# Deformable convolution, selective state-space scan and top-two expert layer

A Trainium2 kernel in Tile, and a series of changes to it. Each change is traced through the code, then its result is given.

`images` normalises each image and writes to DRAM a table of pixel neighbourhoods and one record of indices and corner weights per pixel. The main loop then runs 32 blocks per trip, and each block scans 16 positions of 8 batches as 16 steps of 12 slots. In a step, GpSimd and VectorE multiply the state (`ht`, `ud`) by the decay `et` into `mt` and `md`, TensorE forms the new input in `up` and `ud` and contracts the product into `yp`, and VectorE adds input and product back into the state. The generators `conv`, `project` and `behind` prepare later blocks and finish the last one between these slots, sharing three PSUM banks through `take` and `free`. Semaphores are derived from the accesses to each tile in the order in which the code issues them, so the place of a call in the slot sequence decides which value a reader gets.

## The inputs

The reference program's inputs, by name, type and shape:

~~~text
x: float32 [8, 128, 64, 64]
L0_conv_w_off: float32 [27, 128, 3, 3]
L0_conv_b_off: float32 [27]
L0_conv_weight: float32 [128, 128, 3, 3]
L0_conv_bias: float32 [128]
L1_attn_W_in: float32 [128, 512]
L1_attn_W_delta: float32 [256, 256]
L1_attn_W_B: float32 [256, 256]
L1_attn_W_C: float32 [256, 256]
L1_attn_W_out: float32 [256, 128]
L1_attn_A: float32 [256, 256]
L1_attn_D: float32 [256]
L1_ffn_router_w: float32 [128, 8]
L1_ffn_router_b: float32 [8]
L1_ffn_expert_w: float32 [8, 128, 128]
L1_ffn_expert_b: float32 [8, 128]
~~~

## The kernel

This version passes the check below.

~~~python
from contextlib import ExitStack
import concourse.bass as bass
import concourse.tile as tile
from concourse import mybir
from concourse._compat import with_exitstack
from concourse.masks import make_identity
FP = mybir.dt.float32
BF = mybir.dt.bfloat16
I32 = mybir.dt.int32
AF = mybir.ActivationFunctionType
ALU = mybir.AluOpType
AX = mybir.AxisListType
P = 128
IMG = 64
NPIX = IMG * IMG
NT = NPIX // P
TAPS = 9
PADW = IMG + 2
CELLS = IMG + 1
NCELL = CELLS * CELLS
DIN = 256
NH = 2
NEXP = 8
QI = 8
BL = 16
CH = 2
NCH = BL // CH
CT = CH * QI
GD = 14
NG = 19
GCOL = 20 * CT
RROW = GD * GCOL
KR = 9 * GD
NP = QI // 2
QP = 3
REC = 5 * TAPS
BODY = 32
NBLOCK = NPIX // BL
NSLOT = 12
LAG = 3
CONV_AT = 76
LOADS = 52
@with_exitstack
def kernel_body(
    ctx: ExitStack,
    tc: tile.TileContext,
    x: bass.AP,
    w_off: bass.AP,
    b_off: bass.AP,
    w_conv: bass.AP,
    b_conv: bass.AP,
    w_in: bass.AP,
    w_delta: bass.AP,
    w_b: bass.AP,
    w_c: bass.AP,
    w_out: bass.AP,
    a_t: bass.AP,
    router_w: bass.AP,
    router_b: bass.AP,
    expert_w: bass.AP,
    expert_b: bass.AP,
    out: bass.AP,
):
    nc = tc.nc
    NB = x.shape[0]
    const = ctx.enter_context(tc.tile_pool(name="const", bufs=1))
    dram = ctx.enter_context(
        tc.tile_pool(name="dram", bufs=1, space=bass.MemoryType.DRAM)
    )
    ident = const.tile([P, P], FP, name="ident")
    make_identity(nc, ident)
    ones1 = const.tile([1, P], FP, name="ones1")
    nc.gpsimd.memset(ones1, 1.0)
    rank = const.tile([P, NEXP], FP, name="rank")
    nc.gpsimd.iota(
        rank, pattern=[[-1, NEXP]], base=NEXP,
        channel_multiplier=0, allow_small_or_imprecise_dtypes=True,
    )
    wconv_sb = const.tile([P, TAPS, P], FP, name="wconv_sb")
    nc.scalar.dma_start(out=wconv_sb, in_=w_conv)
    win_sb = const.tile([P, 2 * DIN], FP, name="win_sb")
    nc.sync.dma_start(out=win_sb, in_=w_in)
    wdelta_sb = const.tile([P, 2, 19 * GD + 32], FP, name="wdelta_sb")
    nc.vector.memset(wdelta_sb, 0.0)
    nc.scalar.dma_start(
        out=wdelta_sb[:, :, :DIN], in_=w_delta.rearrange("(k p) d -> p k d", p=P)
    )
    wb_sb = const.tile([P, 2, DIN], FP, name="wb_sb")
    nc.sync.dma_start(out=wb_sb, in_=w_b.rearrange("(k p) n -> p k n", p=P))
    wc_sb = const.tile([P, 2, DIN], FP, name="wc_sb")
    nc.scalar.dma_start(out=wc_sb, in_=w_c.rearrange("(k p) n -> p k n", p=P))
    wout_sb = const.tile([P, 2, P], FP, name="wout_sb")
    nc.sync.dma_start(out=wout_sb, in_=w_out.rearrange("(k p) c -> p k c", p=P))
    rw_sb = const.tile([P, NEXP], FP, name="rw_sb")
    nc.sync.dma_start(out=rw_sb, in_=router_w)
    ew_sb = const.tile([P, NEXP * P], FP, name="ew_sb")
    nc.scalar.dma_start(
        out=ew_sb.rearrange("p (e c) -> p e c", e=NEXP),
        in_=expert_w.rearrange("e d c -> d e c"),
    )
    eb_sb = const.tile([NEXP, P], FP, name="eb_sb")
    nc.sync.dma_start(out=eb_sb, in_=expert_b)
    bconv_sb = const.tile([1, P], FP, name="bconv_sb")
    nc.sync.dma_start(out=bconv_sb, in_=b_conv.unsqueeze(0))
    rb_sb = const.tile([P, NEXP], FP, name="rb_sb")
    nc.sync.dma_start(out=rb_sb, in_=router_b.partition_broadcast(P))
    alhs = const.tile([P, NG, DIN], BF, name="alhs")
    nc.vector.memset(alhs, 0.0)
    table = dram.tile([NB * NCELL, 4 * P], FP, name="table")
    xl = dram.tile([NB, P, NPIX + 2 * BL], FP, name="xl")
    recs = dram.tile([NB, NPIX + 2 * BL, REC], FP, name="recs")
    adr = dram.tile([DIN, 3, DIN], BF, name="adr")
    pr = [dram.tile([3, 3, NP, 2, 2, BL, DIN], BF, name=f"pr{k}") for k in range(2)]
    rz = [
        dram.tile([GD, 9 * NCH * RROW + GCOL], BF, name=f"rz{k}") for k in range(2)
    ]
    def prepare():
        with tc.tile_pool(name="pre", bufs=1) as pre, tc.tile_pool(
            name="preps", bufs=2, space=bass.MemoryType.PSUM
        ) as pps:
            a_sb = pre.tile([P, NH, DIN], FP, name="a_sb")
            nc.sync.dma_start(out=a_sb, in_=a_t.rearrange("(h p) d -> p h d", p=P))
            at = pre.tile([P, 2, DIN], FP, name="at")
            for k in range(2):
                tp = pps.tile([P, 512], FP, name="tp")
                for h in range(NH):
                    nc.tensor.transpose(
                        tp[:, P * h : P * h + P], a_sb[:, h, P * k : P * k + P], ident
                    )
                nc.scalar.copy(at[:, k, :], tp[:, :DIN])
            ap = pre.tile([P, 2, 3, DIN], BF, name="ap")
            for j in range(3):
                nc.vector.tensor_copy(ap[:, :, j, :], at)
                if j < 2:
                    nc.vector.tensor_sub(at, at, ap[:, :, j, :])
            for k in range(2):
                nc.sync.dma_start(out=adr[P * k : P * k + P], in_=ap[:, k])
            full = GD * (NG - 1)
            body = adr[:full].rearrange("(g q) i n -> q g i n", q=GD)
            for i in range(3):
                for j in range(3):
                    r0 = 3 * i + j
                    nc.sync.dma_start(
                        out=alhs[r0 : KR : 9, : NG - 1, :], in_=body[:, :, i, :]
                    )
                    nc.scalar.dma_start(
                        out=alhs[r0 : 9 * (DIN - full) : 9, NG - 1, :],
                        in_=adr[full:, i, :],
                    )
            zr = pre.tile([GD * 8, 9 * RROW + GCOL // 8], BF, name="zr")
            nc.vector.memset(zr, 0.0)
            for k in range(2):
                nc.sync.dma_start(
                    out=rz[k].rearrange("q (r x) -> (q r) x", r=8), in_=zr
                )
            zf = pre.tile([P, 512], FP, name="zf")
            nc.vector.memset(zf, 0.0)
            for b in range(NB):
                nc.sync.dma_start(out=xl[b, :, NPIX:], in_=zf[:, : 2 * BL])
                nc.scalar.dma_start(out=recs[b, NPIX:, :], in_=zf[: 2 * BL, :REC])
            tab = table.rearrange("(b y x) (q c) -> b y x q c", x=CELLS, y=CELLS, q=4)
            for b in range(NB):
                for q in range(4):
                    dy, dx = divmod(q, 2)
                    nc.sync.dma_start(
                        out=tab[b, dy * IMG, :, q, :], in_=zf[:CELLS, :P]
                    )
                    nc.scalar.dma_start(
                        out=tab[b, :, dx * IMG, q, :], in_=zf[:CELLS, :P]
                    )
    def rstd_of(pool, var, shape, eps, name):
        s = pool.tile(shape, FP, name=f"{name}_s")
        nc.vector.tensor_scalar(s, var, eps, None, ALU.add)
        nc.scalar.activation(s, s, AF.Sqrt)
        r = pool.tile(shape, FP, name=f"{name}_r")
        nc.vector.reciprocal(r, s)
        return r
    def images():
        with ExitStack() as es:
            one = es.enter_context(tc.tile_pool(name="one", bufs=1))
            big = es.enter_context(tc.tile_pool(name="big", bufs=1))
            small = es.enter_context(tc.tile_pool(name="small", bufs=1))
            vp = es.enter_context(tc.tile_pool(name="vp", bufs=3))
            ps = es.enter_context(
                tc.tile_pool(name="ps", bufs=2, space=bass.MemoryType.PSUM)
            )
            gavg = one.tile([P, P], FP, name="gavg")
            nc.gpsimd.memset(gavg, 0.25)
            nc.gpsimd.affine_select(
                out=gavg, in_=gavg, compare_op=ALU.is_ge, fill=0.0, base=0,
                pattern=[[-4, 32], [0, 4]], channel_multiplier=1,
            )
            nc.gpsimd.affine_select(
                out=gavg, in_=gavg, compare_op=ALU.is_ge, fill=0.0, base=3,
                pattern=[[4, 32], [0, 4]], channel_multiplier=-1,
            )
            basey = one.tile([P, NT, 3, 3], FP, name="basey")
            basex = one.tile([P, NT, 3, 3], FP, name="basex")
            for r in range(2):
                rows = slice(64 * r, 64 * r + 64)
                nc.gpsimd.iota(
                    basey[rows], pattern=[[2, NT], [1, 3], [0, 3]], base=r - 1,
                    channel_multiplier=0, allow_small_or_imprecise_dtypes=True,
                )
                nc.gpsimd.iota(
                    basex[rows], pattern=[[0, NT], [0, 3], [1, 3]], base=-1,
                    channel_multiplier=1, allow_small_or_imprecise_dtypes=True,
                )
            woff_sb = one.tile([P, TAPS, 27], FP, name="woff_sb")
            nc.sync.dma_start(out=woff_sb, in_=w_off)
            boff_sb = one.tile([27, 1], FP, name="boff_sb")
            nc.sync.dma_start(out=boff_sb, in_=b_off.unsqueeze(1))
            first = one.tile([P, 1], FP, name="first")
            nc.vector.memset(first, float(CELLS + 1))
            with tc.For_i(0, NB, 1) as b:
                image(b, big, small, vp, ps, gavg, basey, basex, woff_sb, boff_sb, first)
    def image(b, big, small, vp, ps, gavg, basey, basex, woff_sb, boff_sb, first):
        xb = big.tile([P, NPIX], FP, name="xb")
        src = x[bass.ds(b, 1)].rearrange("o c n -> c (o n)")
        stats = small.tile([P, 8, 6], FP, name="stats")
        for i in range(8):
            cols = slice(512 * i, 512 * i + 512)
            (nc.sync if i % 2 == 0 else nc.scalar).dma_start(
                out=xb[:, cols], in_=src[:, cols]
            )
            nc.vector.bn_stats(stats[:, i, :], xb[:, cols])
        nc.scalar.dma_start(
            out=xl[bass.ds(b, 1), :, :NPIX].rearrange("o c n -> c (o n)"), in_=xb
        )
        mv = small.tile([P, 2], FP, name="mv")
        nc.vector.bn_aggr(mv, stats.rearrange("p a b -> p (a b)"))
        gm_ps = ps.tile([P, 512], FP, tag="pa", name="gm_ps")
        nc.tensor.matmul(gm_ps[:, 0:1], gavg, mv[:, 0:1], start=True, stop=True)
        gmean = small.tile([P, 1], FP, name="gmean")
        nc.vector.tensor_copy(gmean, gm_ps[:, 0:1])
        dev = small.tile([P, 1], FP, name="dev")
        nc.vector.tensor_sub(dev, mv[:, 0:1], gmean)
        var2 = small.tile([P, 1], FP, name="var2")
        nc.vector.scalar_tensor_tensor(var2, dev, dev, mv[:, 1:2], ALU.mult, ALU.add)
        gv_ps = ps.tile([P, 512], FP, tag="pb", name="gv_ps")
        nc.tensor.matmul(gv_ps[:, 0:1], gavg, var2, start=True, stop=True)
        grstd = rstd_of(small, gv_ps[:, 0:1], [P, 1], 1e-5, "g")
        xpad = big.tile([P, PADW, PADW], FP, name="xpad")
        nc.gpsimd.memset(xpad[:, 0, :], 0.0)
        nc.gpsimd.memset(xpad[:, PADW - 1, :], 0.0)
        nc.gpsimd.memset(xpad[:, 1 : PADW - 1, 0], 0.0)
        nc.gpsimd.memset(xpad[:, 1 : PADW - 1, PADW - 1], 0.0)
        xn = big.tile([P, NPIX], FP, name="xn")
        for i in range(4):
            cols = slice(1024 * i, 1024 * i + 1024)
            nc.vector.tensor_scalar(
                xn[:, cols], xb[:, cols], gmean, grstd, ALU.subtract, ALU.mult
            )
            nc.gpsimd.tensor_copy(
                xpad[:, 1 + 16 * i : 17 + 16 * i, 1 : 1 + IMG],
                xn[:, cols].rearrange("p (y x) -> p y x", x=IMG),
            )
        tab = table.rearrange("(b y x) (q c) -> b y x q c", x=CELLS, y=CELLS, q=4)
        xtok = big.tile([P, NT, P], FP, name="xtok")
        for i in range(NT // 4):
            tp = ps.tile([P, 4, P], FP, tag="pa", name="tp")
            for k in range(4):
                t = 4 * i + k
                nc.tensor.transpose(tp[:, k, :], xn[:, P * t : P * t + P], ident)
            if i % 2 == 0:
                nc.scalar.copy(xtok[:, 4 * i : 4 * i + 4, :], tp)
            else:
                nc.vector.tensor_copy(xtok[:, 4 * i : 4 * i + 4, :], tp)
            for q in range(4):
                dy, dx = divmod(q, 2)
                for r in range(2):
                    y0 = 8 * i + r - dy + 1
                    (nc.sync if r == 0 else nc.scalar).dma_start(
                        out=tab[
                            bass.ds(b, 1), y0 : y0 + 7 : 2, 1 - dx : 1 - dx + IMG, q, :
                        ].rearrange("o y x c -> x (o y) c"),
                        in_=xtok[64 * r : 64 * r + 64, 4 * i : 4 * i + 4, :],
                    )
        om = big.tile([P, NT, 27], FP, name="om")
        for i in range(NT // 4):
            op = ps.tile([P, 512], FP, tag="pb", name="op")
            for tap in range(TAPS):
                kh, kw = divmod(tap, 3)
                nc.tensor.matmul(
                    op[:27, :],
                    woff_sb[:, tap, :],
                    xpad[:, 8 * i + kh : 8 * i + kh + 8, kw : kw + IMG],
                    start=(tap == 0),
                    stop=(tap == TAPS - 1),
                )
            om_t = vp.tile([27, 512], FP, name="om_t")
            nc.vector.tensor_scalar(om_t, op[:27, :], boff_sb, None, ALU.add)
            omp = ps.tile([P, 4, 27], FP, tag="pa", name="omp")
            for k in range(4):
                nc.tensor.transpose(
                    omp[:, k, :], om_t[:, P * k : P * k + P], ident[:27, :27]
                )
            nc.scalar.copy(om[:, 4 * i : 4 * i + 4, :], omp)
        def tmp(name):
            return small.tile([P, NT, TAPS], FP, name=name)
        def cell(base, lo, name):
            pos = tmp(f"pos{name}")
            nc.vector.tensor_tensor(
                pos, om[:, :, lo : lo + TAPS],
                base.rearrange("p t a b -> p t (a b)"), ALU.add,
            )
            nc.vector.tensor_scalar(pos, pos, -1.0, float(IMG), ALU.max, ALU.min)
            whole = small.tile([P, NT, TAPS], I32, name=f"whole{name}")
            nc.vector.tensor_copy(whole, pos)
            low = tmp(f"low{name}")
            nc.vector.tensor_copy(low, whole)
            over = tmp(f"over{name}")
            nc.vector.tensor_tensor(over, low, pos, ALU.is_gt)
            nc.vector.tensor_sub(low, low, over)
            nc.vector.tensor_scalar(low, low, float(IMG - 1), None, ALU.min)
            nc.vector.tensor_sub(pos, pos, low)
            return low, pos
        ylow, wy = cell(basey, 0, "y")
        xlow, wx = cell(basex, TAPS, "x")
        idxf = tmp("idxf")
        nc.vector.tensor_scalar(idxf, ylow, float(CELLS), first, ALU.mult, ALU.add)
        nc.vector.tensor_add(idxf, idxf, xlow)
        rec = small.tile([P, NT, REC], FP, name="rec")
        nc.vector.tensor_copy(rec.bitcast(I32)[:, :, :TAPS], idxf)
        nc.vector.tensor_scalar(first, first, float(NCELL), None, ALU.add)
        msk = tmp("msk")
        nc.scalar.activation(msk, om[:, :, 18:27], AF.Exp, scale=-1.0)
        nc.vector.tensor_scalar(msk, msk, 1.0, None, ALU.add)
        nc.vector.reciprocal(msk, msk)
        wq = rec[:, :, TAPS:].rearrange("p t (k q) -> p t k q", q=4)
        cy, cx = tmp("cy"), tmp("cx")
        nc.vector.tensor_scalar(cy, wy, -1.0, 1.0, ALU.mult, ALU.add)
        nc.vector.tensor_scalar(cx, wx, -1.0, 1.0, ALU.mult, ALU.add)
        nc.vector.tensor_mul(cy, cy, msk)
        nc.vector.tensor_mul(wy, wy, msk)
        nc.vector.tensor_mul(wq[:, :, :, 0], cy, cx)
        nc.vector.tensor_mul(wq[:, :, :, 1], cy, wx)
        nc.vector.tensor_mul(wq[:, :, :, 2], wy, cx)
        nc.vector.tensor_mul(wq[:, :, :, 3], wy, wx)
        nc.sync.dma_start(
            out=recs[bass.ds(b, 1), :NPIX, :].rearrange("o (t p) x -> p (o t) x", p=P),
            in_=rec,
        )
    prepare()
    images()
    fix = ctx.enter_context(tc.tile_pool(name="fix", bufs=1))
    one = ctx.enter_context(tc.tile_pool(name="wk1", bufs=1))
    two = ctx.enter_context(tc.tile_pool(name="wk2", bufs=2))
    psf = ctx.enter_context(
        tc.tile_pool(name="psf", bufs=1, space=bass.MemoryType.PSUM)
    )
    def several(n, shape, dt, name):
        return [fix.tile(shape, dt, name=f"{name}{k}") for k in range(n)]
    et = several(2, [P, CH, QI, NH, DIN], FP, "et")
    mt = several(4, [P, 2, NH, DIN], FP, "mt")
    md = fix.tile([P, 2, NH, DIN], FP, name="md")
    ht = several(QP, [P, 2, NH, DIN], FP, "ht")
    rt = several(2, [KR, RROW], BF, "rt")
    uu = several(2, [P, 2, 2, CH, DIN], BF, "uu")
    zc = several(2, [P, NH * QI * CH + 2, 32], FP, "zc")
    ctt = several(2, [P, NH, P], FP, "ctt")
    dlt = several(2, [P, DIN], FP, "dlt")
    szt = several(2, [P, DIN], FP, "szt")
    qt = several(2, [P, 1], FP, "qt")
    ttt = several(4, [P, P], FP, "ttt")
    tnt = fix.tile([P, P], FP, name="tnt")
    ud = psf.tile([P, 2, NH, DIN], FP, name="ud")
    up = psf.tile([P, 2, NH, DIN], FP, name="up")
    yp = psf.tile([P, 512], FP, name="yp")
    banks = [psf.tile([P, 512], FP, name=f"bank{k}") for k in range(3)]
    for k in range(2):
        nc.vector.memset(uu[k], 0.0)
        nc.gpsimd.memset(zc[k], 0.0)
    held = [None]
    def take():
        while held[0] is not None:
            yield 1
        held[0] = banks.pop(0)
        return held[0]
    def free():
        banks.append(held[0])
        held[0] = None
    class Work:
        def __init__(self):
            self.threads = []
        def add(self, gen, at=0):
            self.threads.append([gen, at])
        def step(self, slot):
            for t in list(self.threads):
                if t[1] <= slot:
                    n = next(t[0], None)
                    if n is None:
                        self.threads.remove(t)
                    else:
                        t[1] = slot + n
        def shift(self, n):
            for t in self.threads:
                t[1] -= n
    def parts(ps_in, dst):
        nc.scalar.copy(dst(0), ps_in)
        yield LAG
        nc.vector.tensor_sub(ps_in, ps_in, dst(0))
        yield 2
        nc.scalar.copy(dst(1), ps_in)
        yield LAG
        nc.vector.tensor_sub(dst(2), ps_in, dst(1))
    def norm(pool, src, dst, name):
        st = pool.tile([P, 6], FP, name=f"{name}_st")
        nc.vector.bn_stats(st, src)
        yield 1
        mv = pool.tile([P, 2], FP, name=f"{name}_mv")
        nc.vector.bn_aggr(mv, st)
        v = pool.tile([P, 1], FP, name=f"{name}_v")
        nc.vector.tensor_scalar(v, mv[:, 1:2], 1e-5, None, ALU.add)
        yield 1
        r = pool.tile([P, 1], FP, name=f"{name}_r")
        nc.vector.tensor_scalar(
            r.bitcast(I32), v.bitcast(I32), 1, None, ALU.logical_shift_right
        )
        nc.vector.tensor_scalar(
            r.bitcast(I32), r.bitcast(I32), -1.0, float(0x5F3759DF), ALU.mult, ALU.add
        )
        u = pool.tile([P, 1], FP, name=f"{name}_u")
        f = 1.0
        for _ in range(3):
            yield 1
            nc.vector.tensor_scalar(u, v, r, r, ALU.mult, ALU.mult)
            nc.vector.tensor_scalar(r, u, -3.0 / (f * f), r, ALU.add, ALU.mult)
            f = -f * f * f / 2
        yield 1
        nc.vector.tensor_scalar(r, r, f, None, ALU.mult)
        nc.vector.tensor_scalar(u, mv[:, 0:1], r, -1.0, ALU.mult, ALU.mult)
        yield 2
        nc.scalar.activation(dst, src, AF.Identity, bias=u, scale=r)
        yield 3
    def halves(ps_out, pairs):
        n = len(pairs)
        for i, (lhs, rhs) in enumerate(pairs):
            nc.tensor.matmul(ps_out, lhs, rhs, start=(i == 0), stop=(i == n - 1))
            if i == n - 1 or i % 2 == 1 or ps_out.free_size() > P:
                yield 1
    def conv(b0, l0, kt):
        rec = two.tile([P, REC], FP, name="rec")
        for b in range(QI):
            nc.sync.dma_start(
                out=rec[BL * b : BL * b + BL],
                in_=recs[b0 + b, bass.ds(l0, BL), :],
            )
        xt = one.tile([P, QI, BL], FP, name="xt")
        nc.sync.dma_start(
            out=xt,
            in_=xl[b0 : b0 + QI, :, bass.ds(l0, BL)].rearrange("b c l -> c b l"),
        )
        yield LOADS
        vt = one.tile([P, TAPS + 1, P], FP, tag="bulk", name="vt")
        gs, ws = {}, {}
        def gather(j):
            g = two.tile([P, 4 * P], FP, name="g", bufs=4)
            nc.gpsimd.indirect_dma_start(
                out=g,
                out_offset=None,
                in_=table,
                in_offset=bass.IndirectOffsetOnAxis(
                    ap=rec.bitcast(I32)[:, j : j + 1], axis=0
                ),
            )
            gs[j] = g
        for j in range(2):
            gather(j)
            yield 4
        for j in range(TAPS):
            if j + 2 < TAPS:
                gather(j + 2)
                yield 1
            g = gs.pop(j)
            w = two.tile([P, 4 * P], FP, name="w")
            for q in range(4):
                c0 = TAPS + 4 * j + q
                nc.scalar.activation(
                    w[:, P * q : P * q + P], g[:, P * q : P * q + P], AF.Copy,
                    scale=rec[:, c0 : c0 + 1],
                )
                yield 1
            yield 1
            wk = yield from take()
            for q in range(4):
                nc.tensor.matmul(
                    wk[:, :P], w[:, P * q : P * q + P], ident,
                    start=(q == 0), stop=(q == 3),
                )
                if q == 1:
                    yield 1
            nc.scalar.copy(vt[:, j, :], wk[:, :P])
            free()
            yield 1
        wk = yield from take()
        yield from halves(
            wk[:, :P],
            [(xt.rearrange("p b l -> p (b l)"), ident), (ones1, bconv_sb)]
            + [(vt[:, tap, :], wconv_sb[:, tap, :]) for tap in range(TAPS)],
        )
        nc.scalar.copy(ttt[kt], wk[:, :P])
        free()
        yield 4
        tn = one.tile([P, P], FP, name="tn")
        yield from norm(one, ttt[kt], tn, "t")
        wk = yield from take()
        nc.tensor.transpose(wk[:, :P], tn, ident)
        nc.scalar.copy(tnt, wk[:, :P])
        free()
    def project(k):
        wk = yield from take()
        nc.tensor.matmul(wk[:, :DIN], tnt, win_sb[:, :DIN], start=True, stop=True)
        yield 1
        nc.tensor.matmul(wk[:, DIN:], tnt, win_sb[:, DIN:], start=True, stop=True)
        xs = one.tile([P, DIN], FP, name="xs")
        nc.scalar.copy(xs, wk[:, :DIN])
        yield 1
        nc.scalar.activation(wk[:, :DIN], wk[:, DIN:], AF.Tanh, scale=0.5)
        yield 1
        z = one.tile([P, DIN], FP, name="z")
        nc.scalar.mul(z, wk[:, DIN:], 0.5)
        yield LAG
        nc.vector.scalar_tensor_tensor(
            szt[k], wk[:, :DIN], 1.0, z, ALU.add, ALU.mult
        )
        free()
        yield 1
        wk = yield from take()
        for h in range(2):
            nc.tensor.matmul(
                wk[:, P * h : P * h + P], win_sb[:, P * h : P * h + P], tnt,
                start=True, stop=True,
            )
            yield 1
        xst = one.tile([P, 2, P], FP, name="xst")
        nc.scalar.copy(xst, wk[:, :DIN].rearrange("p (a b) -> p a b", a=2))
        free()
        yield 3
        wk = yield from take()
        yield from halves(
            wk[:, :DIN], [(xst[:, h, :], wdelta_sb[:, h, :DIN]) for h in range(2)]
        )
        nc.scalar.copy(dlt[k], wk[:, :DIN])
        yield 1
        dpt = one.tile([P, 3, DIN], BF, name="dpt")
        yield from parts(wk[:, :DIN], lambda j: dpt[:, j, :])
        free()
        for p in range(NP):
            for i in range(3):
                nc.sync.dma_start(
                    out=pr[k].rearrange("i j p w b l n -> i p w (b l) j n")[i, p, 1],
                    in_=dpt[32 * p : 32 * p + 32],
                )
        yield 1
        dst = one.tile([P, 3, NCH, 5, CT], BF, name="dst")
        xlb = xst.rearrange("p h (b l) -> p h l b", b=QI)
        for g0 in range(0, 5, 2):
            n = min(2, 5 - g0)
            wk = yield from take()
            for gg in range(n):
                for h in range(2):
                    for a in range(4):
                        d0 = GD * min(5 * a + g0 + gg, 19)
                        nc.tensor.matmul(
                            wk[32 * a : 32 * a + 32, P * gg : P * gg + P],
                            wdelta_sb[:, h, d0 : d0 + 32], xlb[:, h],
                            start=(h == 0), stop=(h == 1),
                        )
                    yield 1
            yield from parts(
                wk[:, : P * n].rearrange("p (g c t) -> p c g t", g=n, c=NCH),
                lambda j: dst[:, j, :, g0 : g0 + n, :],
            )
            free()
            yield 1
        for a in range(4):
            for i in range(3):
                c0 = 3 * i * NCH * RROW
                c1 = c0 + 3 * NCH * RROW
                nc.sync.dma_start(
                    out=rz[k][:, c0:c1].rearrange("q (m x) -> q m x", x=RROW)[
                        :, :, 5 * a * CT : 5 * a * CT + 5 * CT
                    ],
                    in_=dst[32 * a : 32 * a + GD].rearrange("q j c g t -> q (j c) (g t)"),
                )
        yield 1
        wk = yield from take()
        yield from halves(
            wk[:, :DIN], [(xst[:, h, :], wb_sb[:, h, :]) for h in range(2)]
        )
        yield LAG
        nc.vector.tensor_mul(wk[:, :DIN], wk[:, :DIN], xs)
        yield 1
        bx = one.tile([P, DIN], FP, name="bx")
        nc.scalar.copy(bx, wk[:, :DIN])
        yield 1
        bpt = one.tile([P, 3, DIN], BF, name="bpt")
        yield from parts(wk[:, :DIN], lambda j: bpt[:, j, :])
        free()
        for p in range(NP):
            for j in range(3):
                nc.sync.dma_start(
                    out=pr[k].rearrange("i j p w b l n -> j p w (b l) i n")[j, p, 0],
                    in_=bpt[32 * p : 32 * p + 32],
                )
        yield 1
        wk = yield from take()
        for hn in range(NH):
            for h in range(2):
                nc.tensor.matmul(
                    wk[:, P * hn : P * hn + P], wc_sb[:, h, P * hn : P * hn + P],
                    xst[:, h, :], start=(h == 0), stop=(h == 1),
                )
            yield 1
        nc.scalar.copy(ctt[k], wk[:, :DIN].rearrange("p (a b) -> p a b", a=NH))
        free()
        yield 1
        wk = yield from take()
        yield from halves(
            wk[:, :DIN], [(xst[:, h, :], wc_sb[:, h, :]) for h in range(2)]
        )
        yield LAG
        nc.vector.tensor_mul(wk[:, :DIN], wk[:, :DIN], bx)
        yield 1
        nc.vector.tensor_reduce(qt[k], wk[:, :DIN], AX.X, ALU.add)
        free()
    def behind(b0, l0, k, kt):
        nc.vector.scalar_tensor_tensor(
            yp[:, :DIN], dlt[k], qt[k], yp[:, :DIN], ALU.mult, ALU.add
        )
        yield 1
        y = one.tile([P, DIN], FP, name="y")
        nc.vector.tensor_mul(y, yp[:, :DIN], szt[k])
        yield 1
        wk = yield from take()
        for h in range(2):
            nc.tensor.transpose(
                wk[:, P * h : P * h + P], y[:, P * h : P * h + P], ident
            )
        yt = one.tile([P, DIN], FP, name="yt")
        nc.scalar.copy(yt, wk[:, :DIN])
        free()
        yield 3
        wk = yield from take()
        yield from halves(
            wk[:, :P],
            [(ident, ttt[kt])]
            + [(yt[:, P * h : P * h + P], wout_sb[:, h, :]) for h in range(2)],
        )
        t2 = one.tile([P, P], FP, name="t2")
        nc.scalar.copy(t2, wk[:, :P])
        free()
        yield LAG
        tn2 = one.tile([P, P], FP, name="tn2")
        yield from norm(one, t2, tn2, "m")
        wk = yield from take()
        nc.tensor.transpose(wk[:, :P], tn2, ident)
        tn2t = one.tile([P, P], FP, name="tn2t")
        nc.scalar.copy(tn2t, wk[:, :P])
        free()
        yield 3
        wk = yield from take()
        nc.tensor.matmul(wk[:, :NEXP], tn2t, rw_sb, start=True, stop=True)
        yield LAG
        pr_, hit = wk[:, :NEXP], wk[:, NEXP : 2 * NEXP]
        top, at = wk[:, 16:18], wk[:, 18:20]
        sm, mx = wk[:, 20:21], wk[:, 21:22]
        mask = one.tile([P, 2, NEXP], FP, name="mask")
        nc.vector.tensor_add(pr_, pr_, rb_sb)
        nc.vector.tensor_reduce(mx, pr_, AX.X, ALU.max)
        nc.vector.tensor_scalar(pr_, pr_, mx, None, ALU.subtract)
        yield 2
        nc.scalar.activation(pr_, pr_, AF.Exp)
        yield LAG
        nc.vector.tensor_reduce(sm, pr_, AX.X, ALU.add)
        nc.vector.reciprocal(sm, sm)
        yield 1
        nc.vector.tensor_scalar(pr_, pr_, sm, None, ALU.mult)
        yield 1
        for kk in range(2):
            nc.vector.tensor_reduce(top[:, kk : kk + 1], pr_, AX.X, ALU.max)
            nc.vector.scalar_tensor_tensor(
                hit, pr_, top[:, kk : kk + 1], rank, ALU.is_equal, ALU.mult
            )
            yield 1
            nc.vector.tensor_reduce(at[:, kk : kk + 1], hit, AX.X, ALU.max)
            nc.vector.tensor_scalar(
                mask[:, kk, :], hit, at[:, kk : kk + 1], None, ALU.is_equal
            )
            yield 1
            if kk == 0:
                nc.vector.scalar_tensor_tensor(
                    pr_, mask[:, 0, :], -2.0, pr_, ALU.mult, ALU.add
                )
        nc.vector.tensor_reduce(sm, top, AX.X, ALU.add)
        nc.vector.reciprocal(sm, sm)
        yield 1
        nc.vector.tensor_scalar(top, top, sm, None, ALU.mult)
        nc.vector.tensor_scalar(hit, mask[:, 0, :], top[:, 0:1], None, ALU.mult)
        yield 1
        gate = one.tile([P, NEXP], FP, name="gate")
        nc.vector.scalar_tensor_tensor(
            gate, mask[:, 1, :], top[:, 1:2], hit, ALU.mult, ALU.add
        )
        free()
        yield 2
        se = one.tile([P, NEXP, P], FP, name="se")
        for hf in range(4):
            wk = yield from take()
            nc.tensor.matmul(
                wk[:, :DIN], tn2t, ew_sb[:, DIN * hf : DIN * hf + DIN],
                start=True, stop=True,
            )
            for j in range(2):
                ex = 2 * hf + j
                nc.scalar.activation(
                    se[:, ex, :], wk[:, P * j : P * j + P], AF.Copy,
                    scale=gate[:, ex : ex + 1],
                )
                if j == 1:
                    free()
                yield 1
        wk = yield from take()
        nc.tensor.transpose(wk[:NEXP, :P], gate, ident)
        gt = one.tile([NEXP, P], FP, name="gt")
        nc.scalar.copy(gt, wk[:NEXP, :P])
        free()
        yield 3
        wk = yield from take()
        yield from halves(
            wk[:, :P],
            [(t2, ident), (eb_sb, gt)] + [(se[:, ex, :], ident) for ex in range(NEXP)],
        )
        ot = one.tile([P, P], FP, name="ot")
        nc.scalar.copy(ot, wk[:, :P])
        free()
        nc.sync.dma_start(
            out=out[b0 : b0 + QI, :, bass.ds(l0, BL)].rearrange("b c l -> c b l"),
            in_=ot.rearrange("p (b l) -> p b l", b=QI),
        )
    def load_r(k, c):
        nc.sync.dma_start(
            out=rt[c % 2],
            in_=rz[k].rearrange("q x -> (q x)")[: KR * NCH * RROW].rearrange(
                "(p c x) -> p c x", p=KR, c=NCH
            )[:, c, :],
        )
    def load_u(k, c):
        for p in range(NP):
            nc.sync.dma_start(
                out=uu[c % 2][32 * p : 32 * p + 9].rearrange("r w b l n -> r (w b) (l n)"),
                in_=pr[k].rearrange("i j p w b l n -> p (i j) (w b) (l n)")[
                    p, :, :, CH * DIN * c : CH * DIN * c + CH * DIN
                ],
            )
    def copy_c(k, c):
        nc.scalar.copy(
            zc[c % 2].rearrange("p s x -> p (s x)")[:, 31 : 31 + 32 * NH * QI * CH].rearrange(
                "p (s x) -> p s x", x=32
            )[:, :, 0].rearrange("p (m l) -> p m l", l=CH),
            ctt[k].rearrange("p h (b c l) -> p (h b) c l", b=QI, l=CH)[:, :, c, :],
        )
    def decay(c, g):
        n = min(GD, DIN - GD * g)
        ps = banks.pop(0)
        rv = rt[c % 2].rearrange("p (q g t) -> p q g t", q=GD, t=CT)[:, :n, g, :]
        for h in range(NH):
            nc.tensor.matmul(
                ps[:, n * CT * h : n * CT * h + n * CT].rearrange(
                    "p (q t) -> p q t", q=n
                ),
                alhs[:KR, g, P * h : P * h + P], rv, start=True, stop=True,
            )
        nc.scalar.activation(
            et[c % 2][:, :, :, :, GD * g : GD * g + n].rearrange(
                "p l b h d -> p h (l b) d"
            ),
            ps[:, : 2 * n * CT].rearrange("p (h d t) -> p h t d", h=NH, d=n),
            AF.Exp,
        )
        banks.append(ps)
    def unit(c, lo, p):
        rows = slice(32 * p, 32 * p + 9)
        for h in range(NH):
            for b in range(2):
                nc.tensor.matmul(
                    (up if p < QP else ud)[:, b, h],
                    uu[c % 2][rows, 0, b, lo, P * h : P * h + P],
                    uu[c % 2][rows, 1, b, lo, :], start=True, stop=True,
                )
    def buf(j, p):
        return mt[(QP * j + p) % 4] if p < QP else md
    def product(j, c, lo, p):
        (nc.gpsimd if p < QP else nc.vector).tensor_tensor(
            buf(j, p), et[c % 2][:, lo, 2 * p : 2 * p + 2],
            ht[p] if p < QP else ud, ALU.mult,
        )
    def add(j, p):
        if p < QP:
            nc.vector.tensor_tensor(ht[p], buf(j, p), up, ALU.add)
        else:
            nc.vector.tensor_tensor(ud, md, ud, ALU.add)
    def contract(j, c, lo, p):
        r = j % BL
        for h in range(NH):
            for b in range(2):
                s0 = 32 * (CH * (QI * h + 2 * p + b) + lo) + 31 - (BL * b + r)
                nc.tensor.matmul(
                    yp[32 * p : 32 * p + 32, :DIN],
                    zc[c % 2].rearrange("p s x -> p (s x)")[:, s0 : s0 + 32],
                    buf(j, p)[:, b, h, :],
                    start=(r == 0 and h == 0 and b == 0),
                    stop=(r == BL - 1 and h == NH - 1 and b == 1),
                )
    def after(k, c, n):
        return ((k + (c + n) // NCH) % 2, (c + n) % NCH)
    last = []
    def scan_block(s, work):
        k = s % 2
        for c in range(NCH):
            for lo in range(CH):
                j0 = CH * c + lo
                j = BL * s + j0
                if lo == 0:
                    load_u(*after(k, c, 1))
                    load_r(*after(k, c, 2))
                for p in range(QP):
                    product(j, c, lo, p)
                for sl in range(NSLOT):
                    g = NSLOT * lo + sl
                    if g < NG:
                        decay((c + 1) % NCH, g)
                    work(NSLOT * j0 + sl)
                    if sl == 0:
                        product(j, c, lo, 3)
                        if last:
                            contract(*last.pop())
                    elif sl == 1:
                        unit(c, lo, 0)
                    elif sl == 3:
                        unit(c, lo, 3)
                        add(j, 0)
                    elif sl == 4:
                        contract(j, c, lo, 0)
                    elif sl == 5:
                        add(j, 3)
                        unit(c, lo, 1)
                    elif sl == 6:
                        contract(j, c, lo, 3)
                    elif sl == 7:
                        add(j, 1)
                        if lo == 0:
                            copy_c(*after(k, c, 1))
                    elif sl == 8:
                        contract(j, c, lo, 1)
                    elif sl == 9:
                        unit(c, lo, 2)
                    elif sl == 11:
                        add(j, 2)
                        last.append((j, c, lo, 2))
    def run(gen):
        for _ in gen:
            pass
    for b0 in range(0, NB, QI):
        run(conv(b0, 0, 0))
        run(project(0))
        run(conv(b0, BL, 1))
        for p in range(QP):
            nc.vector.memset(ht[p], 0.0)
        nc.vector.memset(ud, 0.0)
        load_r(0, 0)
        load_r(0, 1)
        load_u(0, 0)
        copy_c(0, 0)
        for g in range(NG):
            decay(0, g)
        with tc.For_i(0, NBLOCK * BL, BODY * BL) as i0:
            with tc.manual_schedule():
                work = Work()
                for s in range(BODY):
                    work.add(project(1 - s % 2))
                    work.add(conv(b0, i0 + BL * (s + 2), (s + 2) % 4), CONV_AT - LOADS)
                    scan_block(s, work.step)
                    assert not [t for t in work.threads]
                    work.threads.insert(
                        0, [behind(b0, i0 + BL * s, s % 2, s % 4), 2]
                    )
                contract(*last.pop())
                run(work.threads[0][0])
def kernel(
    x, L0_conv_w_off, L0_conv_b_off, L0_conv_weight, L0_conv_bias,
    L1_attn_W_in, L1_attn_W_delta, L1_attn_W_B, L1_attn_W_C, L1_attn_W_out,
    L1_attn_A, L1_attn_D,
    L1_ffn_router_w, L1_ffn_router_b, L1_ffn_expert_w, L1_ffn_expert_b,
):
    import numpy as np
    import concourse.bacc as bacc
    from concourse.bass_utils import run_bass_kernel_spmd
    arrays = {
        "x": x.reshape(x.shape[0], P, NPIX),
        "w_off": L0_conv_w_off.transpose(1, 2, 3, 0).reshape(P, TAPS, 27),
        "b_off": L0_conv_b_off,
        "w_conv": L0_conv_weight.transpose(1, 2, 3, 0).reshape(P, TAPS, P),
        "b_conv": L0_conv_bias,
        "w_in": L1_attn_W_in,
        "w_delta": L1_attn_W_delta,
        "w_b": L1_attn_W_B,
        "w_c": L1_attn_W_C,
        "w_out": L1_attn_W_out,
        "a_t": L1_attn_A.T,
        "router_w": L1_ffn_router_w,
        "router_b": L1_ffn_router_b,
        "expert_w": L1_ffn_expert_w,
        "expert_b": L1_ffn_expert_b,
    }
    arrays = {f"in_{k}": np.ascontiguousarray(v) for k, v in arrays.items()}
    nc = bacc.Bacc("TRN2", target_bir_lowering=False, num_devices=1)
    args = [
        nc.dram_tensor(k, v.shape, mybir.dt.from_np(v.dtype), kind="ExternalInput").ap()
        for k, v in arrays.items()
    ]
    args.append(
        nc.dram_tensor("out_0", (x.shape[0], P, NPIX), FP, kind="ExternalOutput").ap()
    )
    with tile.TileContext(nc) as tc:
        kernel_body(tc, *args)
    r = run_bass_kernel_spmd(nc, [arrays], core_ids=[0])
    return r.results[0]["out_0"].reshape(x.shape)
~~~

## The check

Each version is built for the chip and then run in the instruction-level simulator with its race detector on. The run must end, and the outputs must be finite and agree with the reference within bounds. A version can fail by a data race (a PSUM bank conflict among them), a semaphore race, a deadlock, NaN or inf, wrong values, a read of memory that it has not written, or a refusal by the build. The simulator fills memory that was never written with NaN and refuses most reads of bytes that still belong to an earlier tile. Tile gives a tile its slot at its first write; tiles of one tag take their slots in the order in which the code first writes them, while other ready work may be reordered; a deadlock over slots is found when the kernel is built.

## Change 1, to the kernel above

~~~diff
--- before.py
+++ after.py
@@ -825,7 +825,7 @@
                 if lo == 0:
                     load_u(*after(k, c, 1))
                     load_r(*after(k, c, 2))
-                for p in range(QP):
+                for p in range(2):
                     product(j, c, lo, p)
                 for sl in range(NSLOT):
                     g = NSLOT * lo + sl
@@ -836,6 +836,7 @@
                         product(j, c, lo, 3)
                         if last:
                             contract(*last.pop())
+                        product(j, c, lo, 2)
                     elif sl == 1:
                         unit(c, lo, 0)
                     elif sl == 3:
~~~

The product for pair 2 is issued in slot 0, after the deferred `contract`, instead of before the slots with pairs 0 and 1. Two things are to be checked: whether every reader of the `mt` buffer that `buf(j, 2)` names is done before the moved `product` writes it, and whether that `product` reads `ht[2]` between the previous step's `add` and `add(j, 2)`.

`buf` returns `mt[(QP * j + p) % 4]`, so with `QP = 3` the moved `product` writes `mt[(3j + 2) % 4]`. Four positions earlier in the rotation stands 3(j − 1) + 1, which is `buf(j - 1, 1)`. Its readers in step j − 1 are `add` in slot 7 and `contract` in slot 8, both issued before step j begins. The deferred `contract` of slot 0 reads index 3j − 1, another of the four buffers, which pair 0 of step j + 1 writes next. Every earlier reader of the target therefore precedes the write, and `add(j, 2)` in slot 11 follows it.

`add` writes `ht[2]` in slot 11 of every step. Slot 0 of step j lies after slot 11 of step j − 1 and before slot 11 of step j, so `product` reads exactly the state left by step j − 1. The other operand holds too: during chunk c, `decay((c + 1) % NCH, g)` fills `et[(c + 1) % 2]`, and `et[c % 2]` is next written in chunk c + 1, after both steps of chunk c.

Verdict: it passes the check.

Result: the version passed the check.

## Change 2, on top of change 1

~~~diff
--- before.py
+++ after.py
@@ -31,7 +31,7 @@
 GCOL = 20 * CT
 RROW = GD * GCOL
 KR = 9 * GD
-NP = QI // 2
+PAIRS = ((0, 2), (1, 3), (5, 7), (4, 6))
 QP = 3
 REC = 5 * TAPS
 BODY = 32
@@ -110,7 +110,7 @@
     xl = dram.tile([NB, P, NPIX + 2 * BL], FP, name="xl")
     recs = dram.tile([NB, NPIX + 2 * BL, REC], FP, name="recs")
     adr = dram.tile([DIN, 3, DIN], BF, name="adr")
-    pr = [dram.tile([3, 3, NP, 2, 2, BL, DIN], BF, name=f"pr{k}") for k in range(2)]
+    pr = [dram.tile([3, 3, QI // 2, 2, 2, BL, DIN], BF, name=f"pr{k}") for k in range(2)]
     rz = [
         dram.tile([GD, 9 * NCH * RROW + GCOL], BF, name=f"rz{k}") for k in range(2)
     ]
@@ -546,7 +546,7 @@
         dpt = one.tile([P, 3, DIN], BF, name="dpt")
         yield from parts(wk[:, :DIN], lambda j: dpt[:, j, :])
         free()
-        for p in range(NP):
+        for p in range(QI // 2):
             for i in range(3):
                 nc.sync.dma_start(
                     out=pr[k].rearrange("i j p w b l n -> i p w (b l) j n")[i, p, 1],
@@ -598,7 +598,7 @@
         bpt = one.tile([P, 3, DIN], BF, name="bpt")
         yield from parts(wk[:, :DIN], lambda j: bpt[:, j, :])
         free()
-        for p in range(NP):
+        for p in range(QI // 2):
             for j in range(3):
                 nc.sync.dma_start(
                     out=pr[k].rearrange("i j p w b l n -> j p w (b l) i n")[j, p, 0],
@@ -747,7 +747,7 @@
             )[:, c, :],
         )
     def load_u(k, c):
-        for p in range(NP):
+        for p in range(QI // 2):
             nc.sync.dma_start(
                 out=uu[c % 2][32 * p : 32 * p + 9].rearrange("r w b l n -> r (w b) (l n)"),
                 in_=pr[k].rearrange("i j p w b l n -> p (i j) (w b) (l n)")[
@@ -801,18 +801,20 @@
             nc.vector.tensor_tensor(ht[p], buf(j, p), up, ALU.add)
         else:
             nc.vector.tensor_tensor(ud, md, ud, ALU.add)
-    def contract(j, c, lo, p):
-        r = j % BL
+    def contract(j, c, lo, pairs):
+        l = j % BL
         for h in range(NH):
-            for b in range(2):
-                s0 = 32 * (CH * (QI * h + 2 * p + b) + lo) + 31 - (BL * b + r)
-                nc.tensor.matmul(
-                    yp[32 * p : 32 * p + 32, :DIN],
-                    zc[c % 2].rearrange("p s x -> p (s x)")[:, s0 : s0 + 32],
-                    buf(j, p)[:, b, h, :],
-                    start=(r == 0 and h == 0 and b == 0),
-                    stop=(r == BL - 1 and h == NH - 1 and b == 1),
-                )
+            for r in range(2):
+                for p in pairs:
+                    b = PAIRS[p][r]
+                    s0 = 32 * (CH * (QI * h + b) + lo) + 31 - (BL * (b % 2) + l)
+                    nc.tensor.matmul(
+                        yp[32 * (b // 2) : 32 * (b // 2) + 32, :DIN],
+                        zc[c % 2].rearrange("p s x -> p (s x)")[:, s0 : s0 + 32],
+                        buf(j, p)[:, r, h, :],
+                        start=(l == 0 and h == 0 and b % 2 == 0),
+                        stop=(l == BL - 1 and h == NH - 1 and b % 2 == 1),
+                    )
     def after(k, c, n):
         return ((k + (c + n) // NCH) % 2, (c + n) % NCH)
     last = []
@@ -842,24 +844,20 @@
                     elif sl == 3:
                         unit(c, lo, 3)
                         add(j, 0)
-                    elif sl == 4:
-                        contract(j, c, lo, 0)
                     elif sl == 5:
+                        contract(j, c, lo, (0, 3))
                         add(j, 3)
+                    elif sl == 6:
                         unit(c, lo, 1)
-                    elif sl == 6:
-                        contract(j, c, lo, 3)
                     elif sl == 7:
                         add(j, 1)
                         if lo == 0:
                             copy_c(*after(k, c, 1))
-                    elif sl == 8:
-                        contract(j, c, lo, 1)
                     elif sl == 9:
                         unit(c, lo, 2)
                     elif sl == 11:
                         add(j, 2)
-                        last.append((j, c, lo, 2))
+                        last.append((j, c, lo, (1, 2)))
     def run(gen):
         for _ in gen:
             pass
~~~

`contract` now takes two pairs at a time, choosing batches from a new `PAIRS` table, and runs at slot 5 and, deferred, in the next step's slot 0. Two things are to be checked: whether `buf(j, p)[:, r]` holds batch `PAIRS[p][r]` when `contract` reads it, and whether the deferred `contract` reads `buf(j, 1)` before a later `product` writes that `mt` buffer.

`product` multiplies `et[c % 2][:, lo, 2 * p : 2 * p + 2]` by the state of pair p, and `unit` reads `uu` at `rows = slice(32 * p, 32 * p + 9)` with `b` 0 and 1. Index r of `buf(j, p)`, `ht[p]` and `ud` is therefore batch 2p + r. `contract` sets `b = PAIRS[p][r]` and uses it for the column of `zc` and for the rows of `yp`. The two agree only at (0, 0) and (1, 1), batches 0 and 3. For p = 3, `md` holds batches 6 and 7, while `PAIRS[3]` is (4, 6): the state of batch 7 is contracted with the coefficients of batch 6 and summed into rows 96 to 111, from which `behind` makes the output of batch 6. Batches 1, 2, 4, 5 and 7 receive foreign states in the same way.

`buf(j, 1)` is `mt[(3j + 1) % 4]`, and its next writer is pair 2 of step j + 1, index 3j + 5. Slot 0 issues `contract(*last.pop())` before `product(j, c, lo, 2)`, so that read gets the intended buffer. The batch mismatch alone puts wrong numbers into six batches.

Verdict: it gives wrong values.

Result: the version gave wrong values.

~~~text
output 0 (8, 128, 64, 64): relative error 8.859e-01 (under 2e-2 is asked for); farthest at (6, 126, 62, 19): -710.9692993164062 for 90.39201354980469
~~~

## Change 3, on top of change 1

~~~diff
--- before.py
+++ after.py
@@ -31,7 +31,7 @@
 GCOL = 20 * CT
 RROW = GD * GCOL
 KR = 9 * GD
-NP = QI // 2
+PAIRS = ((0, 2), (1, 3), (5, 7), (4, 6))
 QP = 3
 REC = 5 * TAPS
 BODY = 32
@@ -110,7 +110,7 @@
     xl = dram.tile([NB, P, NPIX + 2 * BL], FP, name="xl")
     recs = dram.tile([NB, NPIX + 2 * BL, REC], FP, name="recs")
     adr = dram.tile([DIN, 3, DIN], BF, name="adr")
-    pr = [dram.tile([3, 3, NP, 2, 2, BL, DIN], BF, name=f"pr{k}") for k in range(2)]
+    pr = [dram.tile([3, 3, QI // 2, 2, 2, BL, DIN], BF, name=f"pr{k}") for k in range(2)]
     rz = [
         dram.tile([GD, 9 * NCH * RROW + GCOL], BF, name=f"rz{k}") for k in range(2)
     ]
@@ -546,7 +546,7 @@
         dpt = one.tile([P, 3, DIN], BF, name="dpt")
         yield from parts(wk[:, :DIN], lambda j: dpt[:, j, :])
         free()
-        for p in range(NP):
+        for p in range(QI // 2):
             for i in range(3):
                 nc.sync.dma_start(
                     out=pr[k].rearrange("i j p w b l n -> i p w (b l) j n")[i, p, 1],
@@ -598,7 +598,7 @@
         bpt = one.tile([P, 3, DIN], BF, name="bpt")
         yield from parts(wk[:, :DIN], lambda j: bpt[:, j, :])
         free()
-        for p in range(NP):
+        for p in range(QI // 2):
             for j in range(3):
                 nc.sync.dma_start(
                     out=pr[k].rearrange("i j p w b l n -> j p w (b l) i n")[j, p, 0],
@@ -747,7 +747,7 @@
             )[:, c, :],
         )
     def load_u(k, c):
-        for p in range(NP):
+        for p in range(QI // 2):
             nc.sync.dma_start(
                 out=uu[c % 2][32 * p : 32 * p + 9].rearrange("r w b l n -> r (w b) (l n)"),
                 in_=pr[k].rearrange("i j p w b l n -> p (i j) (w b) (l n)")[
@@ -781,19 +781,19 @@
         )
         banks.append(ps)
     def unit(c, lo, p):
-        rows = slice(32 * p, 32 * p + 9)
         for h in range(NH):
-            for b in range(2):
+            for r, b in enumerate(PAIRS[p]):
+                rows = slice(32 * (b // 2), 32 * (b // 2) + 9)
                 nc.tensor.matmul(
-                    (up if p < QP else ud)[:, b, h],
-                    uu[c % 2][rows, 0, b, lo, P * h : P * h + P],
-                    uu[c % 2][rows, 1, b, lo, :], start=True, stop=True,
+                    (up if p < QP else ud)[:, r, h],
+                    uu[c % 2][rows, 0, b % 2, lo, P * h : P * h + P],
+                    uu[c % 2][rows, 1, b % 2, lo, :], start=True, stop=True,
                 )
     def buf(j, p):
         return mt[(QP * j + p) % 4] if p < QP else md
     def product(j, c, lo, p):
         (nc.gpsimd if p < QP else nc.vector).tensor_tensor(
-            buf(j, p), et[c % 2][:, lo, 2 * p : 2 * p + 2],
+            buf(j, p), et[c % 2][:, lo, PAIRS[p][0] : PAIRS[p][1] + 1 : 2],
             ht[p] if p < QP else ud, ALU.mult,
         )
     def add(j, p):
@@ -801,18 +801,20 @@
             nc.vector.tensor_tensor(ht[p], buf(j, p), up, ALU.add)
         else:
             nc.vector.tensor_tensor(ud, md, ud, ALU.add)
-    def contract(j, c, lo, p):
-        r = j % BL
+    def contract(j, c, lo, pairs):
+        l = j % BL
         for h in range(NH):
-            for b in range(2):
-                s0 = 32 * (CH * (QI * h + 2 * p + b) + lo) + 31 - (BL * b + r)
-                nc.tensor.matmul(
-                    yp[32 * p : 32 * p + 32, :DIN],
-                    zc[c % 2].rearrange("p s x -> p (s x)")[:, s0 : s0 + 32],
-                    buf(j, p)[:, b, h, :],
-                    start=(r == 0 and h == 0 and b == 0),
-                    stop=(r == BL - 1 and h == NH - 1 and b == 1),
-                )
+            for r in range(2):
+                for p in pairs:
+                    b = PAIRS[p][r]
+                    s0 = 32 * (CH * (QI * h + b) + lo) + 31 - (BL * (b % 2) + l)
+                    nc.tensor.matmul(
+                        yp[32 * (b // 2) : 32 * (b // 2) + 32, :DIN],
+                        zc[c % 2].rearrange("p s x -> p (s x)")[:, s0 : s0 + 32],
+                        buf(j, p)[:, r, h, :],
+                        start=(l == 0 and h == 0 and b % 2 == 0),
+                        stop=(l == BL - 1 and h == NH - 1 and b % 2 == 1),
+                    )
     def after(k, c, n):
         return ((k + (c + n) // NCH) % 2, (c + n) % NCH)
     last = []
@@ -842,24 +844,20 @@
                     elif sl == 3:
                         unit(c, lo, 3)
                         add(j, 0)
-                    elif sl == 4:
-                        contract(j, c, lo, 0)
                     elif sl == 5:
+                        contract(j, c, lo, (0, 3))
                         add(j, 3)
+                    elif sl == 6:
                         unit(c, lo, 1)
-                    elif sl == 6:
-                        contract(j, c, lo, 3)
                     elif sl == 7:
                         add(j, 1)
                         if lo == 0:
                             copy_c(*after(k, c, 1))
-                    elif sl == 8:
-                        contract(j, c, lo, 1)
                     elif sl == 9:
                         unit(c, lo, 2)
                     elif sl == 11:
                         add(j, 2)
-                        last.append((j, c, lo, 2))
+                        last.append((j, c, lo, (1, 2)))
     def run(gen):
         for _ in gen:
             pass
~~~

Batches are regrouped by a `PAIRS` table in `unit`, `product` and `contract`, and `contract` handles two pairs per call, at slot 5 and in the next step's slot 0. Two things are to be checked: whether all three functions place the same batch at index `r` of each pair, and whether the deferred `contract` reads `buf(j, 1)` before the next step's `product` writes that `mt` buffer.

`unit` takes rows from `32 * (b // 2)` and index `b % 2`, which is where `load_u` puts batch b, and writes position r of `up` or `ud`. The slice `PAIRS[p][0] : PAIRS[p][1] + 1 : 2` selects batches 0,2 then 1,3 then 5,7 then 4,6, the same order. `contract` uses `b = PAIRS[p][r]` for position r, and row 32(b // 2) + 16(b % 2) + l equals 16b + l. All three functions agree.

Pairs (0, 3) hold the even batches, one per 32-row quadrant of `yp`, and pairs (1, 2) the odd ones. The Trainium skill's PSUM page says that a first matmul clears the written bits of its bank only in the quadrants it writes, so `start` at l = 0, h = 0 and even b opens each quadrant once, before its odd batch.

`buf(j, 1)` is `mt[(3j + 1) % 4]`, next written by pair 2 of step j + 1. Slot 0 issues `contract(*last.pop())` before that `product`. Pairs 0 and 1 of step j + 1 write indices 3j + 3 and 3j + 4, that is the buffers of `buf(j - 1, 2)` and `buf(j, 0)`, whose contractions are already issued.

Verdict: it passes the check.

Result: the version passed the check.

## Change 4, to the kernel above

~~~diff
--- before.py
+++ after.py
@@ -468,31 +468,41 @@
         for j in range(2):
             gather(j)
             yield 4
-        for j in range(TAPS):
+        v = one.tile([P, 3, P], FP, name="v")
+        for j in range(TAPS + 1):
             if j + 2 < TAPS:
                 gather(j + 2)
                 yield 1
-            g = gs.pop(j)
-            w = two.tile([P, 4 * P], FP, name="w")
+            if j < TAPS:
+                g = gs.pop(j)
+                ws[j] = two.tile([P, 4 * P], FP, name="w")
             for q in range(4):
-                c0 = TAPS + 4 * j + q
-                nc.scalar.activation(
-                    w[:, P * q : P * q + P], g[:, P * q : P * q + P], AF.Copy,
-                    scale=rec[:, c0 : c0 + 1],
-                )
+                if j < TAPS:
+                    c0 = TAPS + 4 * j + q
+                    nc.scalar.activation(
+                        ws[j][:, P * q : P * q + P], g[:, P * q : P * q + P], AF.Copy,
+                        scale=rec[:, c0 : c0 + 1],
+                    )
+                if q == 2 and j > 0:
+                    nc.vector.tensor_reduce(
+                        v[:, (j - 1) % 3, :],
+                        ws.pop(j - 1).rearrange("p (q c) -> p c q", q=4), AX.X, ALU.add,
+                    )
+                if q < 3 or j < TAPS:
+                    yield 1
+            if j > 0 and j % 3 == 0:
+                yield 2
+                wk = yield from take()
+                for t in range(3):
+                    nc.tensor.transpose(wk[:, P * t : P * t + P], v[:, t, :], ident)
+                    if t < 2:
+                        yield 1
+                nc.scalar.copy(
+                    vt[:, j - 3 : j, :], wk[:, : 3 * P].rearrange("p (t c) -> p t c", t=3)
+                )
+                free()
                 yield 1
-            yield 1
-            wk = yield from take()
-            for q in range(4):
-                nc.tensor.matmul(
-                    wk[:, :P], w[:, P * q : P * q + P], ident,
-                    start=(q == 0), stop=(q == 3),
-                )
-                if q == 1:
-                    yield 1
-            nc.scalar.copy(vt[:, j, :], wk[:, :P])
-            free()
-            yield 1
+        yield 3
         wk = yield from take()
         yield from halves(
             wk[:, :P],
~~~

In `conv`, the four weighted corners are summed by `tensor_reduce` into `v`, and three taps at a time are transposed into `vt`, replacing accumulating matmuls against `ident`. Two things are to be checked: whether each tap's sum reaches its own `vt` slice before its `w` slot or `v` third is rewritten, and whether the added tile `v` fits in SBUF beside the other pools.

Trip j fills `ws[j]`, and at `q == 2` of trip j + 1 `tensor_reduce` sums its four corners into `v[:, j % 3, :]`. `w` has two slots, so `ws[j + 2]` reuses the slot of `ws[j]` one trip after that reduction was issued. On trips 3, 6 and 9 the three thirds, which hold taps j − 3 to j − 1 in order, are transposed into 384 columns of one bank and copied to `vt[:, j - 3 : j, :]`. The next write to `v[:, 0, :]` comes at `q == 2` of the following trip, behind those transposes. The extra trip, j = 9, reduces tap 8 and gathers nothing, so all nine slices are written before `halves` reads them.

`v` takes 3 × 128 × 4 = 1,536 bytes per partition. Padded to 32 bytes, the pools alive here hold 30,144 (`const`), 141,888 (`fix`), 27,808 (`wk1`, with `v`) and 12,672 (`wk2`), together 212,512 bytes. The Trainium skill's SBUF page gives about 208 KiB usable, 212,992 bytes. The pools of `prepare` and `images` are closed by then, so `v` fits.

Verdict: it passes the check.

Result: the version passed the check.

## Change 5, on top of change 3

~~~diff
--- before.py
+++ after.py
@@ -781,19 +781,19 @@
         )
         banks.append(ps)
     def unit(c, lo, p):
+        rows = slice(32 * p, 32 * p + 9)
         for h in range(NH):
-            for r, b in enumerate(PAIRS[p]):
-                rows = slice(32 * (b // 2), 32 * (b // 2) + 9)
+            for b in range(2):
                 nc.tensor.matmul(
-                    (up if p < QP else ud)[:, r, h],
-                    uu[c % 2][rows, 0, b % 2, lo, P * h : P * h + P],
-                    uu[c % 2][rows, 1, b % 2, lo, :], start=True, stop=True,
+                    (up if p < QP else ud)[:, b, h],
+                    uu[c % 2][rows, 0, b, lo, P * h : P * h + P],
+                    uu[c % 2][rows, 1, b, lo, :], start=True, stop=True,
                 )
     def buf(j, p):
         return mt[(QP * j + p) % 4] if p < QP else md
     def product(j, c, lo, p):
         (nc.gpsimd if p < QP else nc.vector).tensor_tensor(
-            buf(j, p), et[c % 2][:, lo, PAIRS[p][0] : PAIRS[p][1] + 1 : 2],
+            buf(j, p), et[c % 2][:, lo, 2 * p : 2 * p + 2],
             ht[p] if p < QP else ud, ALU.mult,
         )
     def add(j, p):
@@ -827,7 +827,7 @@
                 if lo == 0:
                     load_u(*after(k, c, 1))
                     load_r(*after(k, c, 2))
-                for p in range(2):
+                for p in range(QP):
                     product(j, c, lo, p)
                 for sl in range(NSLOT):
                     g = NSLOT * lo + sl
@@ -838,7 +838,6 @@
                         product(j, c, lo, 3)
                         if last:
                             contract(*last.pop())
-                        product(j, c, lo, 2)
                     elif sl == 1:
                         unit(c, lo, 0)
                     elif sl == 3:
~~~

`unit` and `product` go back to consecutive batches, and the pair 2 `product` returns to the start of the step, while `contract` keeps its `PAIRS` indexing. Two things are to be checked: whether `buf(j, p)[:, r]` holds the batch `PAIRS[p][r]` that `contract` assumes, and whether the deferred `contract` reads `buf(j - 1, 1)` before `product` for pair 2 writes that `mt` buffer.

`product` again slices `2 * p : 2 * p + 2`, and `unit` again takes `rows = slice(32 * p, 32 * p + 9)`, so index r of `buf(j, p)` is batch 2p + r. `contract` still chooses `b = PAIRS[p][r]`. Pair 3 holds batches 6 and 7 in `md`, while `PAIRS[3]` is (4, 6), so the state of batch 7 meets the coefficients of batch 6 and lands in rows 96 to 111 of `yp`, which become the output of batch 6. Only (0, 0) and (1, 1) match; outputs 1, 2, 4, 5, 6 and 7 are built from another batch's state.

`buf(j, 2)` is `mt[(3j + 2) % 4]`, the same buffer as `buf(j - 1, 1)`. The loop `for p in range(QP)` writes it before slot 0 runs `contract(*last.pop())` for pairs (1, 2) of step j − 1. This is a second fault: pair 1 is contracted from pair 2's new product. It touches only `PAIRS[1]`, batches 1 and 3. `md` is outside the rotation, so what reaches batch 6 comes from the mismatch of indices. Both faults feed the same comparison of outputs.

Verdict: it gives wrong values.

Result: the version gave wrong values.

~~~text
output 0 (8, 128, 64, 64): relative error 9.561e-01 (under 2e-2 is asked for); farthest at (6, 126, 62, 19): -710.9692993164062 for 90.39201354980469
~~~

## Change 6, on top of change 3

~~~diff
--- before.py
+++ after.py
@@ -827,7 +827,7 @@
                 if lo == 0:
                     load_u(*after(k, c, 1))
                     load_r(*after(k, c, 2))
-                for p in range(2):
+                for p in range(QP):
                     product(j, c, lo, p)
                 for sl in range(NSLOT):
                     g = NSLOT * lo + sl
@@ -838,7 +838,6 @@
                         product(j, c, lo, 3)
                         if last:
                             contract(*last.pop())
-                        product(j, c, lo, 2)
                     elif sl == 1:
                         unit(c, lo, 0)
                     elif sl == 3:
~~~

The `product` for pair 2 moves from slot 0, after the deferred `contract`, to the start of the step with pairs 0 and 1. Two things are to be checked: whether the deferred `contract` has read `buf(j - 1, 1)` before `product` writes `buf(j, 2)`, and whether that `product` reads `ht[2]` only after the previous step's `add` has updated it.

`last.append((j, c, lo, (1, 2)))` in slot 11 leaves pairs 1 and 2 of a step to be contracted in slot 0 of the next. For step j that call reads `buf(j - 1, 1)`, which is `mt[(3j - 2) % 4]`, equal to `mt[(3j + 2) % 4]`. That is also `buf(j, 2)`. With `for p in range(QP)`, `product(j, c, lo, 2)` writes it before the slots begin, so the later `contract(*last.pop())` takes step j's product of batches 5 and 7 for step j − 1's product of batches 1 and 3. It multiplies them with the `zc` columns of batches 1 and 3 and adds them into rows 16 to 31 and 48 to 63 of `yp`. Only the contraction after the last step of a trip escapes. The read is ordered behind the write, so there is no race, only the wrong operand.

`add` writes `ht[2]` in slot 11 of step j − 1, and the moved `product` is issued after it, well before `add(j, 2)`, so its own operand is right. The fault lies in the buffer it overwrites: batches 1 and 3 come out wrong.

Verdict: it gives wrong values.

Result: the version gave wrong values.

~~~text
output 0 (8, 128, 64, 64): relative error 5.094e-01 (under 2e-2 is asked for); farthest at (1, 55, 63, 30): 359.7325744628906 for -151.39797973632812
~~~
